# Graph-attention layers, then a binarized graph convolution with adjacency aggregation and normalization

A Trainium2 kernel in Tile, and a series of changes to it. Each change is traced through the code, then its result is given.

For each layer `project` transposes row tiles of the input on TensorE, forms values and most queries by seven-product block multiplication and key blocks by sums of the transposed tiles, and stores the operand blocks to DRAM through the GpSimd queue. `attention` then walks the `NQ * NQ` steps as a software pipeline: scores run `LOOK` steps ahead, followed by the column maximum, shift, exponential, running total, masking by the adjacency block and the value products, which accumulate in PSUM. In the last layer each half is also reduced to 0/1 signs about its row means, multiplied by the binary weights and later aggregated through fp8 adjacency blocks kept in `adj_d`; a count of adjacency entries other than 0 and 1 selects an exact branch. Short-lived SBUF tiles share the 33 slots of tag `s`, and smaller tags such as `adj_b` and `xr` have two. The order in which the code writes the instructions decides which reads and writes depend on which, and the generated semaphores enforce those dependencies and the reuse of slots.

## The inputs

The reference program's inputs, by name, type and shape:

~~~text
x: float32 [3327, 512]
adj: float32 [3327, 3327]
L0_gnn_W_stack: float32 [2, 512, 1024]
L1_gnn_weight: float32 [512, 512]
~~~

## The kernel

This version passes the check below. Parts that the changes do not touch are left out, as marked.

~~~python
from contextlib import ExitStack
import concourse.bass as bass
import concourse.tile as tile
from concourse import mybir
from concourse.bass import ts
from concourse.masks import make_identity
from concourse._compat import with_exitstack
F32 = mybir.dt.float32
F16 = mybir.dt.float16
F8 = mybir.dt.float8e4
BF16 = mybir.dt.bfloat16
I32 = mybir.dt.int32
AF = mybir.ActivationFunctionType
ALU = mybir.AluOpType
AX = mybir.AxisListType
PSUM = bass.MemoryType.PSUM
P = 128
CT = 4
CW = CT * P
HW = CW // 2
NEG_SLOPE = 0.01
EPS = 1e-5
FAR = -1e30
# ... lines 24 to 32 left out
):
    nc = tc.nc
    N, D = x.shape
    L = w_stack.shape[0]
    KD = D // P
    HD = D // 2
    NT = -(-N // P)
    NC = -(-NT // CT)
    NQ = NT // 2
    assert NT % 2 == 0 and D == 4 * P
    def rows(t):
        return min(P, N - t * P)
    def tiles_of(c):
        return range(c * CT, min(NT, (c + 1) * CT))
    def halves_of(c):
        return [g for g in (2 * c, 2 * c + 1) if g < NQ]
    def half_tiles(g):
        return (2 * g, 2 * g + 1)
    def half_cols(g):
        return g * HW, min(HW, N - g * HW)
    keep = ctx.enter_context(tc.tile_pool(name="keep", bufs=1))
    ring = ctx.enter_context(tc.tile_pool(name="ring", bufs=2))
    ops = ctx.enter_context(tc.tile_pool(name="ops", bufs=2))
    small = ctx.enter_context(tc.tile_pool(name="small", bufs=4))
    ps_ch = ctx.enter_context(tc.tile_pool(name="ps_ch", bufs=3, space=PSUM))
    ps_acc = ctx.enter_context(tc.tile_pool(name="ps_acc", bufs=4, space=PSUM))
    ps_tr = ctx.enter_context(tc.tile_pool(name="ps_tr", bufs=1, space=PSUM))
    LOOK = 2 * NQ + 4
    SBUFS = LOOK + 3
    def slot(shape, dtype, name):
        return ring.tile(shape, dtype, tag="s", bufs=SBUFS, name=name)
    ident = keep.tile([P, P], F32, name="ident")
    make_identity(nc, ident)
    ident_h = keep.tile([P, P], BF16, name="ident_h")
    nc.vector.tensor_copy(ident_h, ident)
    ones = keep.tile([P, P], F32, name="ones")
    nc.vector.memset(ones, 1.0)
    eps = keep.tile([P, 1], F32, name="eps")
    nc.vector.memset(eps, EPS)
    mv = keep.tile([P, NT, 2], F32, name="mv")
    nc.vector.memset(mv, 1.0)
    rstd = keep.tile([P, NT], F32, name="rstd")
    cnt = keep.tile([P, NQ * NQ], F32, name="cnt")
    nc.vector.memset(cnt, 0.0)
    pad = P - rows(NT - 1)
    there = keep.tile([P, 2], F32, name="there")
    nc.vector.reduce_sum(there[:, 0:1], ident[:, : P - pad], axis=AX.X)
    nc.vector.tensor_scalar(there[:, 1:2], there[:, 0:1], -1.0, -FAR, ALU.add, ALU.mult)
    wh = [keep.tile([P, 3, HD], F32, name=f"wh{q}") for q in range(NQ)]
    x1_d = tc.dram_tile([N, D], F32, name="x1_d")
    h_d = tc.dram_tile([N, D], F32, name="h_d")
    xw_d = tc.dram_tile([NT, P, D], F16, name="xw_d")
    adj_d = tc.dram_tile([NQ, P, NQ, 7, P], F8, name="adj_d")
    xs_d = [tc.dram_tile([NQ, P, 8, 2, P], F32, name=f"xs_d{l}") for l in range(L)]
    ws_d = [tc.dram_tile([NQ, P, 4, HD], F32, name=f"ws_d{l}") for l in range(L)]
    gs_d = [tc.dram_tile([NC, P, 7, 2, HW], F32, name=f"gs_d{l}") for l in range(L)]
    def load_rows(eng, dst, src, r):
        cut = r - r % 16
        if cut:
            eng.dma_start(out=dst[:cut], in_=src[:cut])
        if cut < r:
            eng.dma_start(out=dst[cut:r], in_=src[cut:r])
    def copy_out(n, dst, src):
        if n % 2:
            nc.scalar.copy(dst, src)
        else:
            nc.vector.tensor_copy(dst, src)
    S1, S2, A11, A12, A21, A22, S3, S4 = range(8)
    B11, B21, B22, T4, T1, T2, T3 = range(7)
    def seven(lane, name, multiply, c11, c12, c21, c22):
        pool, tag = lane
        bank, held = {}, {}
        def product(i, b, start):
            if start:
                bank[b] = pool.tile([P, HW], F32, tag=tag, name=f"p{b}_{name}")
            multiply(i, bank[b], start)
        def copied(i, b):
            if not held:
                two = slot([P, 2, HW], F32, f"h0_{name}"), slot([P, 2, HW], F32, f"h1_{name}")
                held.update(zip(("p1", "p5", "u2", "u3"), (t[:, e] for t in two for e in (0, 1))))
            nc.scalar.copy(held[i], bank[b])
        def add(to, a, b):
            nc.vector.tensor_tensor(to, a, b, ALU.add)
# ... lines 116 to 125 left out
    LEFT = dict(zip(range(1, 8), (A11, A12, S4, A22, S1, S2, S3)))
    RIGHT = dict(zip(range(1, 8), (B11, B21, B22, T4, T1, T2, T3)))
    def left_sums(a11, a12, a21, a22, s1, s2, s3, s4):
        nc.vector.tensor_tensor(s1, a21, a22, ALU.add)
        nc.vector.tensor_tensor(s2, s1, a11, ALU.subtract)
        nc.vector.tensor_tensor(s3, a11, a21, ALU.subtract)
        nc.vector.tensor_tensor(s4, a12, s2, ALU.subtract)
    def right_sums(b11, b12, b21, b22, t1, t2, t3, t4):
        nc.vector.tensor_tensor(t1, b12, b11, ALU.subtract)
        nc.vector.tensor_tensor(t2, b22, t1, ALU.subtract)
        nc.vector.tensor_tensor(t3, b22, b12, ALU.subtract)
        nc.vector.tensor_tensor(t4, b21, t2, ALU.subtract)
    def weave(*lists):
        at = [
            ((i + 0.5) / len(part), n, do)
            for n, part in enumerate(lists) for i, do in enumerate(part)
        ]
        for _, _, do in sorted(at, key=lambda e: e[:2]):
            do()
    ch_lane, acc_lane, tr_lane = (ps_ch, "ch"), (ps_acc, "acc"), (ps_tr, "tr")
    w_rows, wT, m_of, wsum_of = {}, {}, {}, {}
    def load_w(l, h):
        for k in range(KD):
            w_rows[l, h, k] = slot([P, D], F32, f"w{h}_{l}_{k}")
            nc.sync.dma_start(out=w_rows[l, h, k], in_=w_stack[l, ts(k, P), ts(h, D)])
    def transpose_w(l, h, k, lane):
        pool, tag = lane
        pt = pool.tile([P, D], F32, tag=tag, name=f"pwT_{l}_{h}_{k}")
        for d in range(KD):
            nc.tensor.transpose(pt[:, ts(d, P)], w_rows[l, h, d][:, ts(k, P)], ident)
        wT[l, h, k] = slot([P, D], F32, f"wTs_{l}_{h}_{k}")
        copy_out(k, wT[l, h, k], pt)
    def sums_w(l, k):
        if k == 0:
            wsum_of[l] = ops.tile([P, 4, 2, HD], F32, tag="gs", name=f"wsum_{l}")
        lo, hi = w_rows[l, 0, k], w_rows[l, 0, 2 + k]
        right_sums(
            lo[:, :HD], lo[:, HD:], hi[:, :HD], hi[:, HD:],
            *(wsum_of[l][:, i, k] for i in range(4)),
        )
    def product_m(l, lane):
        pm = {}
        def one(d, k):
            if k == 0:
                pool, tag = lane
                pm[d] = pool.tile([P, D], F32, tag=tag, name=f"pm_{l}_{d}")
            nc.tensor.matmul(
                pm[d], wT[l, 0, k][:, ts(d, P)], wT[l, 1, k], start=(k == 0), stop=(k == KD - 1)
            )
            if k == KD - 1:
                copy_out(d, m_of[l][d // 2][:, d % 2], pm[d])
        return [lambda d=d, k=k: one(d, k) for d in range(KD) for k in range(KD)]
    def project(l, pre):
        src = x if l == 0 else x1_d
        xTs, rows_of = {}, {}
        def load_x(c):
            rows_of[c] = []
            for t in tiles_of(c):
                xt = slot([P, D], F32, f"xr_{l}_{t}")
                load_rows(nc.sync, xt, src[t * P : t * P + rows(t), :], rows(t))
                rows_of[c].append(xt)
        def transpose_x(c, k, lane):
            if k == 0:
                xTs[c] = pre.tile([P, KD, CW], F32, tag="xT", bufs=2, name=f"xT_{l}_{c}")
            pool, tag = lane
            pt = pool.tile([P, CW], F32, tag=tag, name=f"pxt_{l}_{c}_{k}")
            w = 0
            for a, t in enumerate(tiles_of(c)):
                r = rows(t)
                nc.tensor.transpose(
                    pt[:, w : w + r], rows_of[c][a][:r, ts(k, P)], ident[:r, :r]
                )
                w += r
            if c:
                nc.scalar.copy(xTs[c][:, k, :w], pt[:, :w])
            else:
                copy_out(k, xTs[c][:, k, :w], pt[:, :w])
            n = len(tiles_of(c)) * P
            if w < n:
                nc.gpsimd.memset(xTs[c][:, k, w:n], 0.0)
        load_x(0)
        wa = pre.tile([P, KD, D], F32, tag="wa", bufs=1, name=f"wa_{l}")
# ... lines 208 to 214 left out
        for k in range(KD):
            transpose_x(0, k, acc_lane)
        if l == 0:
            for h in range(2):
                for k in range(KD):
                    transpose_w(l, h, k, (acc_lane, ch_lane)[h])
        if l == 0:
            for k in range(2):
# ... lines 223 to 225 left out
        wr = {B11: lo[:, :, :HD], B21: hi[:, :, :HD], B22: hi[:, :, HD:]}
        wr.update({i: wsum[:, e] for e, i in enumerate((T1, T2, T3, T4))})
        m = pre.tile([P, KD, D], F32, tag="m", bufs=1, name=f"m_{l}")
        if l == 0:
            m_of[l] = [m[:, 0:2], m[:, 2:4]]
        msum = pre.tile([P, 4, 2, HD], F32, tag="msum", bufs=1, name=f"msum_{l}")
        def left(lo, hi):
            of = {A11: lo[:, :, :HD], A12: hi[:, :, :HD], A21: lo[:, :, HD:], A22: hi[:, :, HD:]}
            of.update({i: msum[:, e] for e, i in enumerate((S1, S2, S3, S4))})
            return of
        ml = left(m[:, 0:2], m[:, 2:4])
        def keys(c, a):
# ... lines 238 to 241 left out
            s34 = slot([P, 2, 2, P], F32, f"s34_{l}_{q}")
            of = {
                A11: xT[:, 0:2, j1], A12: xT[:, 2:4, j1], A21: xT[:, 0:2, j2],
                A22: xT[:, 2:4, j2], S1: s12[:, 0], S2: s12[:, 1], S3: s34[:, 0],
                S4: s34[:, 1],
            }
            left_sums(*(of[i] for i in (A11, A12, A21, A22, S1, S2, S3, S4)))
            to = xs_d[l][q]
            for raw in (A11, A12, A21, A22):
                nc.gpsimd.dma_start(out=to[:, raw], in_=of[raw])
            nc.gpsimd.dma_start(out=to[:, S1 : S2 + 1], in_=s12)
            nc.gpsimd.dma_start(out=to[:, S3 : S4 + 1], in_=s34)
            return of
        def project_values(c, a, lane):
            q = c * CT // 2 + a
            of = {}
            b12 = slot([P, HD], F32, f"wb12_{l}_{q}")
            b11, b21, b22 = (wh[q][:, i] for i in range(3))
            def multiply(i, bank, start):
                for k in range(2):
                    nc.tensor.matmul(
                        bank, of[LEFT[i]][:, k], wr[RIGHT[i]][:, k],
                        start=(start and k == 0), stop=(k == 1), skip_group_check=True,
                    )
            def done():
                t12 = slot([P, 2, HD], F32, f"t12_{l}_{q}")
                t34 = slot([P, 2, HD], F32, f"t34_{l}_{q}")
                right_sums(b11, b12, b21, b22, t12[:, 0], t12[:, 1], t34[:, 0], t34[:, 1])
                nc.gpsimd.dma_start(out=ws_d[l][q][:, 0:2], in_=t12)
                nc.gpsimd.dma_start(out=ws_d[l][q][:, 2:4], in_=t34)
            return (
                [lambda: of.update(keys(c, a))]
                + seven(lane, f"wh_{l}_{q}", multiply, b11, b12, b21, b22) + [done]
            )
        def queries(c, lanes):
            xT = xTs[c]
            gs = {
                i: slot([P, 2, HW], F32, f"gsp_{l}_{c}_{i}")
                for i in (range(7) if len(halves_of(c)) == 2 else (B11, B21))
            }
            def store(*which):
                for i in which:
                    nc.gpsimd.dma_start(out=gs_d[l][c][:, i], in_=gs[i])
            if len(halves_of(c)) == 1:
                def one(e):
                    pg = ps_ch.tile([P, HW], F32, tag="ch", name=f"pg_{l}_{c}_{e}")
                    for k in range(KD):
                        nc.tensor.matmul(
                            pg, m[:, k, ts(e, P)], xT[:, k, :HW],
                            start=(k == 0), stop=(k == KD - 1),
                        )
                    copy_out(e, gs[B11 if e < 2 else B21][:, e % 2], pg)
                return (
                    None, [lambda e=e: one(e) for e in range(KD)] + [lambda: store(B11, B21)], []
                )
            b12 = slot([P, 2, HW], F32, f"b12_{l}_{c}")
            lo, hi = xT[:, 0:2], xT[:, 2:4]
            xr = {B11: lo[:, :, :HW], B21: hi[:, :, :HW], B22: hi[:, :, HW:]}
            for i in (T1, T2, T3, T4):
                xr[i] = slot([P, 2, HW], F32, f"xt_{l}_{c}_{i}")
            def sums():
                right_sums(xr[B11], lo[:, :, HW:], *(xr[i] for i in (B21, B22, T1, T2, T3, T4)))
            def multiply(et):
                def go(i, bank, start):
                    for k in range(2):
                        nc.tensor.matmul(
                            bank, ml[LEFT[i]][:, k, ts(et, P)], xr[RIGHT[i]][:, k],
                            start=(start and k == 0), stop=(k == 1), skip_group_check=True,
                        )
                return go
            def done():
                store(B11, B21, B22)
                right_sums(gs[B11], b12, *(gs[i] for i in (B21, B22, T1, T2, T3, T4)))
                store(T1, T2, T3, T4)
            one, two = (
                seven(lanes[et], f"g_{l}_{c}_{et}", multiply(et), gs[B11][:, et],
                      b12[:, et], gs[B21][:, et], gs[B22][:, et])
                for et in range(2)
            )
            return sums, one, two + [done]
        def sums_m():
            of = left(*m_of[l])
            left_sums(*(of[i] for i in (A11, A12, A21, A22, S1, S2, S3, S4)))
            if l > 0:
                for e in range(2):
                    nc.scalar.copy(m[:, 2 * e : 2 * e + 2], m_of[l][e])
        chains = {}
        def prepare(c):
            start, *chains[c] = queries(c, (ch_lane, ch_lane if c else acc_lane))
            if start:
                start()
        if l == 0:
            first, second = (project_values(0, a, ch_lane) for a in range(2))
            weave(product_m(l, acc_lane), first + second, [lambda: prepare(0)])
            sums_m()
        else:
            first, second = (
                project_values(0, a, lane) for a, lane in enumerate((ch_lane, acc_lane))
            )
            weave(first, second, [sums_m, lambda: prepare(0)])
        for c in range(NC):
            turns = []
            if c + 1 < NC:
                turns = [lambda k=k: transpose_x(c + 1, k, tr_lane) for k in range(KD)]
                turns.append(lambda: prepare(c + 1))
            if c + 2 < NC:
                load_x(c + 2)
            if c == 0:
                weave(*chains[c], turns)
            else:
                one, two = chains[c]
                pairs = []
                for a in range(len(tiles_of(c)) // 2):
                    pairs += project_values(c, a, acc_lane)
                weave(one + two, pairs, turns)
    bw = []
    def binary_weights():
        for k in range(KD):
            wt = ring.tile([P, D], F32, tag="h", name=f"wT_{k}")
            nc.sync.dma_start(out=wt, in_=weightT[ts(k, P), :])
            neg = ring.tile([P, D], BF16, tag="xr", name=f"neg_w_{k}")
            nc.vector.tensor_scalar(neg, wt, 0.0, None, ALU.is_lt)
            sg = keep.tile([P, D], BF16, name=f"bw_{k}")
            nc.vector.scalar_tensor_tensor(sg, wt, 0.0, neg, ALU.is_gt, ALU.subtract)
            bw.append(sg)
    def attention(l, att):
        last = l == L - 1
        steps = [(g, q) for g in range(NQ) for q in range(NQ)]
        ahead = [(c, q, s) for c in range(NC) for q in range(NQ) for s in range(2)]
        sc, top, total, off, adj, acc, gs, xs, ch = ({} for _ in range(9))
        asum, ws, out_ = {}, {}, {}
        WS = 3
        def load_gs(c, q):
            n = 7 if len(halves_of(c)) == 2 else B21 + 1
            gs[c] = ops.tile([P, 7, 2, HW], F32, tag="gs", bufs=2, name=f"gs_{l}_{c}")
            nc.sync.dma_start(out=gs[c][:, :n], in_=gs_d[l][c][:, :n])
        def load_xs(c, q):
            if len(halves_of(c)) == 2:
                groups = (S1, 4), (A22, 3)
            else:
                groups = (A11, 4),
            for i, (a, n) in enumerate(groups):
                t = ops.tile([P, 4 - i, 2, P], F32, tag=f"xs{i}", name=f"xs{i}_{l}_{c}_{q}")
                nc.sync.dma_start(out=t[:, :n], in_=xs_d[l][q][:, a : a + n])
                for e in range(n):
                    xs[c, q, a + e] = t[:, e]
        def product(c, q, bank, a, b, start):
            if start:
                ch[bank] = ps_ch.tile([P, HW], F32, tag="ch", name=f"p{bank}_{l}_{c}_{q}")
            for k in range(2):
                nc.tensor.matmul(
                    ch[bank], xs[c, q, a][:, k], gs[c][:, b, k],
                    start=(start and k == 0), stop=(k == 1), skip_group_check=True,
                )
        def scores(c, q, s):
# ... lines 397 to 402 left out
            def copied(name, bank):
                ch[name] = att.tile([P, HW], F32, tag=name, bufs=1, name=f"{name}_{l}_{c}_{q}")
                nc.scalar.copy(ch[name], ch[bank])
            def z1():
                product(c, q, "Z", A11, B11, True)
                copied("p1", "Z")
            def x2():
                product(c, q, "X", A12, B21, True)
            def add11():
                nc.vector.tensor_tensor(c11, ch["X"], ch["p1"], ALU.add)
            def z6():
                product(c, q, "Z", S2, T2, False)
                copied("u2", "Z")
            def y5():
                product(c, q, "Y", S1, T1, True)
                copied("p5", "Y")
            def z7():
                product(c, q, "Z", S3, T3, False)
                copied("u3", "Z")
            def add22():
                nc.vector.tensor_tensor(c22, ch["p5"], ch["u3"], ALU.add)
            def y3():
                product(c, q, "Y", S4, B22, False)
            def add12():
                nc.vector.tensor_tensor(c12, ch["Y"], ch["u2"], ALU.add)
            def z4():
                product(c, q, "Z", A22, T4, False)
                nc.scalar.copy(c21, ch["Z"])
            def direct(a, k):
                product(c, q, "D", (A11, A12, A21, A22)[2 * a + k], (B11, B21)[k], k == 0)
                if k:
                    nc.scalar.copy(lo[:, a], ch["D"])
            def maximum(i):
# ... lines 436 to 440 left out
                if q == 0:
                    top[i] = att.tile([P, 2, HW], F32, tag=f"top{i % 2}", bufs=1,
                                      name=f"top_{l}_{i}")
                    nc.vector.tensor_copy(top[i], t)
                else:
                    nc.vector.tensor_tensor(top[i], top[i], t, ALU.max)
            if s == 1:
                after.append((-0.05, lambda: maximum(mine[0])))
                if q == NQ - 1:
                    after.extend(column_max(c))
            if len(mine) == 1:
                return [(0.2, lambda: direct(s, 0)), (0.6, lambda: direct(s, 1))]
            if s == 0:
# ... lines 454 to 458 left out
        def column_max(c):
            n = len(tiles_of(c))
            mx = small.tile([P, CT], F32, tag="mx", name=f"mx_{l}_{c}")
            rep = [top[g][:, 1, ts(a, P)] for g in halves_of(c) for a in range(2)]
            def fold():
                for g in halves_of(c):
                    nc.vector.tensor_tensor(
                        top[g][:, 0], top[g][:, 0], top[g][:, 1], ALU.max
                    )
            def across():
                pt = ps_tr.tile([P, CT, P], F32, tag="tr", name=f"ptop_{l}_{c}")
                for i, g in enumerate(halves_of(c)):
                    for a in range(2):
                        nc.tensor.transpose(
# ... lines 473 to 477 left out
            def back():
                pb = ps_tr.tile([P, CW], F32, tag="tr", name=f"poff_{l}_{c}")
                for a in range(n):
                    nc.tensor.transpose(pb[:, ts(a, P)], rep[a], ident)
                for i, g in enumerate(halves_of(c)):
                    off[g] = att.tile([P, 1, HW], F32, tag=f"off{i}", bufs=1,
# ... lines 484 to 486 left out
        def load_adj(g, q):
            i0, n = half_cols(g)
            at = att.tile([P, 2, HW], F32, tag="adj", bufs=4, name=f"adj_{l}_{g}_{q}")
            adj[g, q] = at
            if n < HW:
                nc.gpsimd.memset(at[:, :, n:], 0.0)
            if rows(2 * q + 1) < P:
                nc.gpsimd.memset(at[:, 1], 0.0)
            if rows(2 * q + 1) == P:
                nc.sync.dma_start(
                    out=at[:, :, :n],
                    in_=adjT[2 * q * P : (2 * q + 2) * P, i0 : i0 + n].rearrange(
                        "(a p) i -> p a i", p=P
# ... lines 500 to 502 left out
            for a in range(2):
                j = 2 * q + a
                load_rows(
                    nc.sync, at[:, a, :n],
                    adjT[j * P : j * P + rows(j), i0 : i0 + n], rows(j),
                )
        def shift(g, q):
            s = sc[g, q]
            nc.vector.tensor_tensor(s, s, off[g].to_broadcast([P, 2, HW]), ALU.subtract)
        def exponential(g, q):
            nc.scalar.activation(sc[g, q], sc[g, q], AF.Exp)
        def running(g, q):
            if q == 0:
                total[g] = att.tile([P, 2, HW], F32, tag="total", name=f"total_{l}_{g}")
                nc.vector.tensor_copy(total[g], sc[g, q])
            else:
                nc.vector.tensor_tensor(total[g], total[g], sc[g, q], ALU.add)
        def masked(g, q):
            s = sc[g, q]
            nc.vector.tensor_tensor(s, s, adj[g, q], ALU.mult)
            sums(g, q, s)
        def halved(g, q):
            at = adj[g, q]
            t = att.tile([P, 7, P], F8, tag="adj_b", bufs=2, name=f"ab_{g}_{q}")
            adj[g, q, "b"] = t
            nc.scalar.copy(t[:, 0:2], at[:, :, :P], saturate=False)
            nc.scalar.copy(t[:, 2], at[:, 1, P:], saturate=False)
        def halved_sums(g, q):
            at, t = adj[g, q], adj[g, q, "b"]
            a11, a21, a12, a22 = (at[:, k, ts(i, P)] for k in range(2) for i in range(2))
            s1, s2, s3, s4 = (t[:, i] for i in range(3, 7))
            for to, a, b, op in (
                (s1, a21, a22, ALU.add), (s2, s1, a11, ALU.subtract),
                (s3, a11, a21, ALU.subtract), (s4, a12, s2, ALU.subtract),
            ):
                nc.vector.tensor_tensor(to, a, b, op, saturate=False)
        def keep_blocks(g, q):
            nc.gpsimd.dma_start(out=adj_d[g][:, q], in_=adj.pop((g, q, "b")))
        def exact(g, q):
            at = adj.pop((g, q))
            i = g * NQ + q
            nc.vector.scalar_tensor_tensor(
                at, at, 0.0, at, ALU.is_gt, ALU.not_equal, accum_out=cnt[:, i : i + 1],
            )
        def sums(g, q, s):
            t = att.tile([P, 3, P], F32, tag="as", bufs=3, name=f"as_{l}_{g}_{q}")
            a11, a21, a12, a22 = s[:, 0, :P], s[:, 0, P:], s[:, 1, :P], s[:, 1, P:]
            s2, s3, s4 = (t[:, i] for i in range(3))
            nc.gpsimd.tensor_tensor(s3, a11, a21, ALU.subtract)
            nc.gpsimd.tensor_tensor(a21, a21, a22, ALU.add)
            nc.gpsimd.tensor_tensor(s2, a21, a11, ALU.subtract)
            nc.gpsimd.tensor_tensor(s4, a12, s2, ALU.subtract)
            asum[g, q] = a11, a12, s2, s3, a21, s4, a22
        def load_ws(g, q):
            t = att.tile([P, 4, HD], F32, tag="ws", bufs=WS, name=f"ws_{l}_{g}_{q}")
            nc.sync.dma_start(out=t, in_=ws_d[l][q])
            ws[g, q] = t
        def values(g, q):
            sc.pop((g, q))
            a = asum.pop((g, q))
            t = ws.pop((g, q))
            w = wh[q]
            b = w[:, 0], w[:, 1], t[:, 1], t[:, 2], t[:, 0], w[:, 2], t[:, 3]
            if q == 0:
                acc[g] = [
                    ps_acc.tile([P, 2, HD], F32, tag="acc", name=f"acc_{l}_{g}_{i}")
                    for i in range(4)
                ]
            def one(i):
                nc.tensor.matmul(
                    acc[g][i // 2][:, i % 2], a[i], b[i],
                    start=(q == 0 and i % 2 == 0), stop=(q == NQ - 1), skip_group_check=True,
                )
# ... lines 576 to 579 left out
        def take_out(g, i):
            def s(name):
                out_[name] = att.tile([P, HD], F32, tag=f"o{name}", bufs=1,
                                      name=f"o{name}_{l}_{g}")
                return out_[name]
            if i == 1:
                out_[g] = [
                    ring.tile([P, D], F32, tag="h", name=f"h_{l}_{t}") for t in half_tiles(g)
# ... lines 588 to 602 left out
        def finish(g):
            sm = total[g][:, 0]
            nc.gpsimd.tensor_tensor(sm, sm, total[g][:, 1], ALU.add)
            pz = ps_tr.tile([P, 2, P], F32, tag="tr", name=f"pz_{l}_{g}")
            rz = small.tile([P, 2], F32, tag="rz", name=f"rz_{l}_{g}")
            hs = out_.pop(g)
            mine = half_tiles(g)
            held = {}
            def norm():
                for i in range(2):
                    nc.tensor.transpose(pz[:, i], sm[:, ts(i, P)], ident)
                nc.vector.reduce_sum(rz, pz, axis=AX.X)
                nc.vector.reciprocal(rz, rz)
            def fetch(i):
                t = mine[i]
                span = slice(t * P, t * P + rows(t))
                for name, src in (("xres", x1_d), ("x0", x)) if last else (("xres", x),):
                    xr = ring.tile([P, D], F32, tag="xr", name=f"{name}_{l}_{t}")
                    load_rows(nc.sync, xr, src[span, :], rows(t))
                    held[i, name] = xr
            def residual(i):
                t, hh = mine[i], hs[i]
                r = rows(t)
                span = slice(t * P, t * P + r)
                nc.vector.scalar_tensor_tensor(
                    hh[:r], hh[:r], rz[:r, i : i + 1], held[i, "xres"][:r], ALU.mult, ALU.add
                )
                nc.vector.scalar_tensor_tensor(
                    hh[:r], hh[:r], NEG_SLOPE, hh[:r], ALU.mult, ALU.max
                )
                if last:
                    nc.vector.tensor_tensor(hh[:r], hh[:r], held[i, "x0"][:r], ALU.add)
                load_rows(nc.gpsimd, h_d[span, :] if last else x1_d[span, :], hh, r)
            def sign(i):
                t, hh = mine[i], hs[i]
                r = rows(t)
                st = small.tile([P, 6], F32, tag="bn", name=f"bn_{t}")
                nc.vector.bn_stats(st[:r], hh[:r])
                nc.vector.bn_aggr(mv[:r, t, :], st[:r])
                ba = held[i] = att.tile([P, D], BF16, tag="ba", bufs=1, name=f"ba_{t}")
                nc.vector.tensor_scalar(ba[:r], hh[:r], mv[:r, t, 0:1], None, ALU.is_gt)
            def turn(i):
                r = rows(mine[i])
                pt = ps_tr.tile([P, KD, P], BF16, tag="tr", name=f"pbt_{mine[i]}")
                for k in range(KD):
                    nc.tensor.transpose(pt[:, k, :r], held[i][:r, ts(k, P)], ident_h[:r, :r])
                held[i] = att.tile([P, KD, P], BF16, tag="baT", bufs=1, name=f"baT_{mine[i]}")
                nc.scalar.copy(held[i][:, :, :r], pt[:, :, :r])
            def linear(i):
                t = mine[i]
                r = rows(t)
                pw = ps_tr.tile([P, D], F32, tag="tr", name=f"pxw_{t}")
                for k in range(KD):
                    nc.tensor.matmul(
                        pw[:r], held[i][:, k, :r], bw[k], start=(k == 0), stop=(k == KD - 1)
                    )
                if g == NQ - 1:
                    nc.scalar.copy(xw[t][:r], pw[:r])
                    return
                xh = att.tile([P, D], F16, tag="ba", bufs=1, name=f"xwh_{t}")
                nc.scalar.copy(xh[:r], pw[:r])
                load_rows(nc.gpsimd, xw_d[t], xh, r)
            fetch(0)
            fetch(0)
            if not last:
                return [norm, lambda: residual(0), lambda: fetch(1), lambda: None,
                        lambda: residual(1)]
            return [
                norm, lambda: residual(0), lambda: (sign(0), fetch(1)), lambda: turn(0),
                lambda: linear(0), lambda: residual(1), lambda: sign(1), lambda: turn(1),
                lambda: linear(1),
            ]
        if last:
            binary_weights()
        else:
            end = len(ahead) - LOOK
            early = {}
            for h in range(2):
# ... lines 681 to 685 left out
            def begin_m():
                m_of[l + 1] = [
                    ops.tile([P, 2, D], F32, tag="xs0", name=f"m{e}_{l + 1}") for e in range(2)
                ]
            for k in range(2):
                early[end - 2 + k].append((0.8, lambda k=k: sums_w(l + 1, k)))
            n = len(steps) - end - 2
            early[end + 2] = [(0.2, begin_m)]
            for i, do in enumerate(product_m(l + 1, ch_lane)):
                early.setdefault(end + 2 + i * n // (KD * KD), []).append(
                    (0.3 + 0.4 * (i % 2), do)
                )
        first = NQ * (NQ - 4)
        mine = [i for i, e in enumerate(steps) if e[1] % L == l]
        room = [i for i, e in enumerate(steps[:first]) if e[1] % L != l][2:]
        late = [i for i in mine if i >= first]
        blocks = {i: steps[i] for i in mine if i < first}
        blocks.update(
            {room[n * len(room) // len(late)]: steps[i] for n, i in enumerate(late)}
        )
        later, after = [], []
        for v in range(-LOOK - 4, len(steps)):
            u = v + LOOK
            if 0 <= v + WS - 1 < len(steps):
                load_ws(*steps[v + WS - 1])
            if 0 <= v + 4 < len(steps):
                load_adj(*steps[v + 4])
                if blocks.get(v + 4, steps[v + 4]) != steps[v + 4]:
                    load_adj(*blocks[v + 4])
            for lead, load in ((2, load_xs), (4, load_gs)):
                if 0 <= u + lead < len(ahead):
                    c, q, h = ahead[u + lead]
                    if h == 0 and (lead == 2 or q == 0):
                        load(c, q)
            work, after = after, []
            if 0 <= v + 3 < len(steps):
                s3 = steps[v + 3]
                work += [(0.0, lambda: shift(*s3)), (0.12, lambda: exponential(*s3))]
            if 0 <= v + 2 < len(steps):
                s2 = steps[v + 2]
                work += [(0.01, lambda: running(*s2)), (0.4, lambda: masked(*s2))]
                of = blocks.get(v + 2)
                if of:
                    work += [
                        (-0.1, lambda: halved(*of)), (0.6, lambda: halved_sums(*of)),
                        (0.62, lambda: exact(*of)),
                    ]
                    after.append((0.05, lambda of=of: keep_blocks(*of)))
            if later:
                work += [(0.7, later.pop(0))]
            if 0 <= u < len(ahead):
                work += scores(*ahead[u])
            if v >= 0:
                work += values(*steps[v])
            if not last:
                work += early.get(v, [])
            for _, do in sorted(work, key=lambda e: e[0]):
                do()
            if v >= 0 and steps[v][1] == NQ - 1:
                later += finish(steps[v][0])
            if last:
                load_products(v)
        if not last:
            for do in later:
                do()
            return
        fill = [
            (g, b, p, i) for g in range(2) for b in range(3) for p in range(EARLY)
            for i in BANKS[b]
        ]
        for n, do in zip((4, 16, 48, 8, 12, 12, 12, 8, 8), later):
            do()
            for e in fill[:n]:
                aggregate(*e)
            fill = fill[n:]
        for e in fill:
            aggregate(*e)
        finale(att)
    JL = 2
    NS = -(-NQ // JL)
    EARLY = NQ - 2
    XH = NT // 2
    BANKS = (0, 1), (2, 3), (4, 5), (6,)
    BLOCKS = 0, 1, 4, 5, 3, 6, 2
    xw, xw_tiles, xt, ah, po = {}, [], {}, {}, {}
    def load_products(v):
        first = NQ * (NQ - 3), NQ * NQ - 16
        if v in first:
            xh = ops.tile([P, XH, D], F16, tag="gs", name=f"xw_{len(xw_tiles)}")
            xw_tiles.append(xh)
            for a in range(XH):
                xw[len(xw)] = xh[:, a]
        if v == first[1] and rows(NT - 1) < P:
            nc.gpsimd.memset(xw[NT - 1], 0.0)
# ... lines 780 to 784 left out
        p = v - NQ * (NQ - 1) - 2
        if 0 <= p < EARLY:
            product_sums(p)
        n = v - NQ * NQ + 3 * NS
        if 0 <= n < 3 * NS:
            load_aggregate(*divmod(n, NS))
    def product_sums(p):
        x1, x2 = xw[2 * p], xw[2 * p + 1]
        xt[p] = wh[p].bitcast(F16).rearrange("p a n -> p (a n)")[:, : 4 * HD].rearrange(
            "p (i n) -> p i n", i=4
        )
        right_sums(x1[:, :HD], x1[:, HD:], x2[:, :HD], x2[:, HD:], *(xt[p][:, i] for i in range(4)))
    def load_aggregate(g, s):
        n = min(JL, NQ - s * JL)
        t = slot([P, JL, 7, P], F8, f"ahl_{g}_{s}")
        nc.sync.dma_start(out=t[:, :n], in_=adj_d[g][:, s * JL : s * JL + n])
        for p in range(n):
            ah[g, s * JL + p] = t[:, p]
    def aggregate(g, b, p, i):
        if p == 0 and i == BANKS[b][0]:
            pool, tag = (ps_acc, "acc") if g % 2 else (ps_ch, "ch") if b < 3 else (ps_tr, "tr")
            po[g, b] = pool.tile([P, 2, HD], F32, tag=tag, name=f"agg_{g}_{b}")
        x1, x2, t = xw[2 * p], xw[2 * p + 1], xt[p]
        of = x1[:, :HD], x2[:, :HD], t[:, 1], t[:, 2], t[:, 0], x2[:, HD:], t[:, 3]
        nc.tensor.matmul(
            po[g, b][:, i % 2], ah[g, p][:, BLOCKS[i]], of[i],
            start=(p == 0 and i % 2 == 0), stop=(p == NQ - 1), skip_group_check=True,
        )
    def finale(att):
        g0 = NQ - 1
        c_of, h_of, tmp, out_of = {}, {}, {}, {}
        nmean = small.tile([P, NT], F32, tag="nmean", bufs=1, name="nmean")
        bad = small.tile([P, 1], F32, tag="bad", name="bad")
        flag = small.tile([1, 1], F32, tag="flag", name="flag")
        flag_i = small.tile([1, 1], I32, tag="flag_i", name="flag_i")
        def constants():
            nc.scalar.activation(rstd, mv[:, :, 1], AF.Sqrt, bias=eps)
            nc.vector.reciprocal(rstd, rstd)
            nc.vector.tensor_scalar(nmean, mv[:, :, 0], -1.0, None, ALU.mult)
        def load_h(g):
            for t in half_tiles(g):
                h = h_of[t] = att.tile([P, D], F32, tag="adj", bufs=4, name=f"ho_{t}")
                load_rows(nc.sync, h, h_d[t * P : t * P + rows(t), :], rows(t))
        def standard(t):
            h = h_of[t][: rows(t)]
            r = rows(t)
            nc.scalar.activation(h, h, AF.Identity, bias=nmean[:r, t : t + 1])
            nc.scalar.activation(h, h, AF.Identity, scale=rstd[:r, t : t + 1])
        def take_out(g, b):
            def s(name):
                tmp[name] = att.tile([P, HD], F32, tag=f"o{name}", bufs=1, name=f"a{name}_{g}")
                return tmp[name]
            if b == 0:
                c_of[g] = [ring.tile([P, D], F32, tag="h", name=f"c_{t}") for t in half_tiles(g)]
# ... lines 839 to 846 left out
            elif b == 2:
# ... lines 848 to 850 left out
                nc.vector.tensor_tensor(c12, k[:, 1], c12, ALU.add)
            else:
                nc.vector.tensor_tensor(hi[:, :HD], k[:, 0], tmp["u3"], ALU.add)
        def moments(t, c, tag=""):
# ... lines 855 to 857 left out
            st = small.tile([P, 6], F32, tag="bn", name=f"bo{tag}_{t}")
            nc.vector.bn_stats(st[:r], h)
            m2 = small.tile([P, 2], F32, tag="mv2", name=f"mo{tag}_{t}")
            nc.vector.bn_aggr(m2[:r], st[:r])
            rs = small.tile([P, 1], F32, tag="rs", name=f"rs{tag}_{t}")
            nc.scalar.activation(rs[:r], m2[:r, 1:2], AF.Sqrt, bias=eps[:r])
            out_of[t] = m2, rs
        def scaled(t, eng):
            r = rows(t)
            h = h_of[t][:r]
            m2, rs = out_of[t]
            nc.vector.reciprocal(rs[:r], rs[:r])
            nc.vector.tensor_scalar(h, h, m2[:r, 0:1], rs[:r], ALU.subtract, ALU.mult)
            load_rows(eng, out[t * P : t * P + r, :], h, r)
        def check():
            nc.vector.reduce_max(bad, cnt, axis=AX.X)
            pb = ps_tr.tile([1, P], F32, tag="tr", name="pbad")
            nc.tensor.transpose(pb, bad, ident)
            nc.vector.reduce_max(flag, pb, axis=AX.X)
            nc.vector.tensor_copy(flag_i, flag)
        constants()
        for p in range(EARLY, NQ):
            product_sums(p)
        load_h(0)
        for g in range(NQ):
            todo = [
                (b, p, i) for b in range(4) for p in range(NQ) for i in BANKS[b]
                if g > 1 or b == 3 or p >= EARLY
            ]
            work = [
                ((n + 0.5) / len(todo), lambda e=e: aggregate(g, *e))
                for n, e in enumerate(todo)
            ]
            done = {b: (n + 1) / len(todo) for n, (b, p, i) in enumerate(todo)}
            t1, t2 = half_tiles(g)
            if g + 3 < NQ:
# ... lines 894 to 896 left out
            if g + 1 < NQ:
                work.append((0.5, lambda: load_h(g + 1)))
            work += [(0.1, lambda: standard(t1)), (0.4, lambda: standard(t2))]
            if g == NQ - 2:
                work.append((0.95, check))
            if g < NQ - 1:
                for b in range(3):
                    work.append((done[b] + 0.02, lambda b=b: take_out(g, b)))
                work += [(0.98, lambda: moments(t1, c_of[g][0]))]
            if g > 0:
# ... lines 907 to 911 left out
                ]
            for _, do in sorted(work, key=lambda e: e[0]):
                do()
        inexact = nc.values_load(flag_i[0:1, 0:1], min_val=0, max_val=2 * CW)
        with tc.If(inexact < 1) as cmp:
# ... lines 917 to 924 left out
        with cmp.Else():
            for t in range(NT):
                r = rows(t)
                pf = ps_acc.tile([P, D], F32, tag="acc", name=f"aggf_{t}")
                for j in range(NT):
                    at = slot([P, P], F32, f"af_{t}_{j}")
                    load_rows(
                        nc.sync, at[:, :r],
                        adjT[j * P : j * P + rows(j), t * P : t * P + r], rows(j),
                    )
                    xf = slot([P, D], F32, f"xwf_{t}_{j}")
                    nc.vector.tensor_copy(xf[: rows(j)], xw[j][: rows(j)])
                    nc.tensor.matmul(
                        pf[:r], at[: rows(j), :r], xf[: rows(j)],
                        start=(j == 0), stop=(j == NT - 1),
                    )
                h = h_of[t] = att.tile([P, D], F32, tag="adj", bufs=4, name=f"hf_{t}")
# ... lines 942 to 945 left out
    for l in range(L):
        with tc.tile_pool(name=f"pre{l}", bufs=1, reuse_waits="tile") as pre:
            with tc.manual_schedule():
                project(l, pre)
        with tc.tile_pool(name=f"att{l}", bufs=2, reuse_waits="tile") as att:
            with tc.manual_schedule():
                attention(l, att)
_OUTS = [((3327, 512), "float32")]
def kernel(**inputs):
# ... lines 955 to 959 left out
    laid = {
        "x": inputs["x"],
        "adjT": _np.asarray(inputs["adj"]).T,
        "w_stack": inputs["L0_gnn_W_stack"],
        "weightT": _np.asarray(inputs["L1_gnn_weight"]).T,
# ... lines 965 to 967 left out
    for name, a in laid.items():
        a = _np.ascontiguousarray(a)
        arrays[f"in_{name}_dram"] = a
        args.append(nc.dram_tensor(f"in_{name}_dram", a.shape, _mybir.dt.from_np(a.dtype), kind="ExternalInput").ap())
    for i, (shape, dtype) in enumerate(_OUTS):
        dt = _mybir.dt.from_np(_np.dtype(dtype))
        args.append(nc.dram_tensor(f"out_{i}_dram", shape, dt, kind="ExternalOutput").ap())
# ... lines 975 to 979 left out
~~~

## The check

Each version is built for the chip and then run in the instruction-level simulator with its race detector on. The run must end, and the outputs must be finite and agree with the reference within bounds. A version can fail by a data race (a PSUM bank conflict among them), a semaphore race, a deadlock, NaN or inf, wrong values, a read of memory that it has not written, or a refusal by the build. The simulator fills memory that was never written with NaN and refuses most reads of bytes that still belong to an earlier tile. Tile gives a tile its slot at its first write; tiles of one tag take their slots in the order in which the code first writes them, while other ready work may be reordered; a deadlock over slots is found when the kernel is built.

## Change 1, to the kernel above

This one passes the check and is taken as given; some later changes start from it.

~~~diff
--- before.py
+++ after.py
@@ -325,7 +325,7 @@
             if l > 0:
                 for e in range(2):
                     nc.scalar.copy(m[:, 2 * e : 2 * e + 2], m_of[l][e])
-        chains = {}
+        chains, pairs_of, rest = {}, {}, []
         def prepare(c):
             start, *chains[c] = queries(c, (ch_lane, ch_lane if c else acc_lane))
             if start:
~~~

## Change 2, to the kernel above

~~~diff
--- before.py
+++ after.py
@@ -663,7 +663,6 @@
                 nc.scalar.copy(xh[:r], pw[:r])
                 load_rows(nc.gpsimd, xw_d[t], xh, r)
             fetch(0)
-            fetch(0)
             if not last:
                 return [norm, lambda: residual(0), lambda: fetch(1), lambda: None,
                         lambda: residual(1)]
~~~

The change removes one of the two consecutive `fetch(0)` calls in `finish`, so the rows for the first tile of a half are loaded once. Two things are to be checked: whether `held` has every entry that `residual(0)` reads, and whether the `xr` tiles, written in their new rotation over the ring's slots, each get a slot whose earlier readers have finished.

`fetch(0)` loops over its sources and sets `held[0, "xres"]`, and with `last` also `held[0, "x0"]`. `load_rows` fills rows `[:r]`, in one copy for 128 rows or as 112 and 15 for 127. The removed call set the same keys from the same `span`. `residual(0)`, the second entry of the returned list, reads these keys over `[:r]`, so the call that stays supplies all of them.

Tag `xr` has `bufs=2`. In a layer that is not the last, a fetch writes one tile, and the order `fetch(0)`, `residual(0)`, `fetch(1)`, `residual(1)` leaves one tile pending at a time. In the last layer a fetch writes two tiles and fills both slots, and `fetch(1)` is third in the list, behind `residual(0)`, the only reader of the first pair.

`later.pop(0)` takes one entry per trip, and `finish` recurs every `NQ` = 13 trips against at most nine entries. Each `residual(1)` is therefore written before the next `fetch(0)`, and the load into a reused slot waits for its reads.

Verdict: it passes the check.

Result: the version passed the check.

## Change 3, on top of change 1

~~~diff
--- before.py
+++ after.py
@@ -330,6 +330,7 @@
             start, *chains[c] = queries(c, (ch_lane, ch_lane if c else acc_lane))
             if start:
                 start()
+                rest.append(chains[c][1].pop())
         if l == 0:
             first, second = (project_values(0, a, ch_lane) for a in range(2))
             weave(product_m(l, acc_lane), first + second, [lambda: prepare(0)])
@@ -343,17 +344,23 @@
             turns = []
             if c + 1 < NC:
                 turns = [lambda k=k: transpose_x(c + 1, k, tr_lane) for k in range(KD)]
-                turns.append(lambda: prepare(c + 1))
+                pairs_of[c + 1] = project_values(c + 1, 0, acc_lane)
+                turns += [pairs_of[c + 1].pop(0), lambda: prepare(c + 1)]
+            turns = rest + turns
+            rest = []
             if c + 2 < NC:
                 load_x(c + 2)
             if c == 0:
                 weave(*chains[c], turns)
             else:
                 one, two = chains[c]
-                pairs = []
-                for a in range(len(tiles_of(c)) // 2):
+                pairs = pairs_of[c]
+                for a in range(1, len(tiles_of(c)) // 2):
                     pairs += project_values(c, a, acc_lane)
+                rest.append(pairs.pop())
                 weave(one + two, pairs, turns)
+        for do in rest:
+            do()
     bw = []
     def binary_weights():
         for k in range(KD):
@@ -522,13 +529,14 @@
             nc.vector.tensor_tensor(s, s, adj[g, q], ALU.mult)
             sums(g, q, s)
         def halved(g, q):
-            at = adj[g, q]
-            t = att.tile([P, 7, P], F8, tag="adj_b", bufs=2, name=f"ab_{g}_{q}")
-            adj[g, q, "b"] = t
+            at, t = adj[g, q], adj[g, q, "b"]
             nc.scalar.copy(t[:, 0:2], at[:, :, :P], saturate=False)
             nc.scalar.copy(t[:, 2], at[:, 1, P:], saturate=False)
         def halved_sums(g, q):
-            at, t = adj[g, q], adj[g, q, "b"]
+            at = adj[g, q]
+            t = adj[g, q, "b"] = att.tile(
+                [P, 7, P], F8, tag="adj_b", bufs=2, name=f"ab_{l}_{g}_{q}"
+            )
             a11, a21, a12, a22 = (at[:, k, ts(i, P)] for k in range(2) for i in range(2))
             s1, s2, s3, s4 = (t[:, i] for i in range(3, 7))
             for to, a, b, op in (
@@ -663,7 +671,6 @@
                 nc.scalar.copy(xh[:r], pw[:r])
                 load_rows(nc.gpsimd, xw_d[t], xh, r)
             fetch(0)
-            fetch(0)
             if not last:
                 return [norm, lambda: residual(0), lambda: fetch(1), lambda: None,
                         lambda: residual(1)]
@@ -727,10 +734,10 @@
                 of = blocks.get(v + 2)
                 if of:
                     work += [
-                        (-0.1, lambda: halved(*of)), (0.6, lambda: halved_sums(*of)),
-                        (0.62, lambda: exact(*of)),
+                        (0.6, lambda: halved_sums(*of)), (0.62, lambda: exact(*of)),
+                        (0.61, lambda: halved(*of)),
                     ]
-                    after.append((0.05, lambda of=of: keep_blocks(*of)))
+                    after.append((0.5, lambda of=of: keep_blocks(*of)))
             if later:
                 work += [(0.7, later.pop(0))]
             if 0 <= u < len(ahead):
@@ -753,8 +760,10 @@
             (g, b, p, i) for g in range(2) for b in range(3) for p in range(EARLY)
             for i in BANKS[b]
         ]
-        for n, do in zip((4, 16, 48, 8, 12, 12, 12, 8, 8), later):
+        for e, (n, do) in enumerate(zip((4, 16, 48, 8, 12, 12, 12, 8, 8), later)):
             do()
+            if e == 6:
+                product_sums(EARLY)
             for e in fill[:n]:
                 aggregate(*e)
             fill = fill[n:]
@@ -876,8 +885,7 @@
             nc.vector.reduce_max(flag, pb, axis=AX.X)
             nc.vector.tensor_copy(flag_i, flag)
         constants()
-        for p in range(EARLY, NQ):
-            product_sums(p)
+        product_sums(NQ - 1)
         load_h(0)
         for g in range(NQ):
             todo = [
~~~

The change defers closing steps of `queries` and `project_values` through `rest`, lets `halved_sums` allocate the `adj_b` tile ahead of `halved`, drops a `fetch(0)`, and moves `product_sums(EARLY)` earlier. Two things are to be checked: whether each `done` taken from `chains[c][1]` runs after the products that fill `gs` and `b12`, and whether `keep_blocks` stores a tile with all seven blocks written.

`rest.append(chains[c][1].pop())` takes `done` off the chain inside `prepare`. `prepare(0)` runs in the weave ahead of `for c in range(NC):`, so `rest` already holds chunk 0's `done` when trip 0 executes `turns = rest + turns`. Those seven entries then enter `weave(*chains[c], turns)` together with the chains that fill chunk 0's `gs`.

`weave` sorts by `(i + 0.5) / len(part)`, which puts `done` at 0.5 / 7 = 0.07. `gs[B11][:, et]` sums products 1 and 2 of seven, as `add11` does for the scores; even with 14 entries in a chain the second entry would stand at 1.5 / 14 = 0.11. `store(B11, B21, B22)` thus issues its DMA from `gs[B11]` ahead of the tile's writes. The tile has no slot yet, its bytes belong to another tile, and the read is refused; a chip would store stale bytes.

`halved_sums` at 0.6 allocates its tile and writes blocks 3 to 6, `halved` at 0.61 adds 0 to 2 to that tile, and `keep_blocks` follows at 0.5 of the next trip. All seven blocks are written there, and `project` precedes `attention` in any case.

Verdict: it reads memory that it has not written, or goes out of bounds.

Result: the version read memory that it had not written, or went out of bounds.

~~~text
RuntimeError: Attempt to read data for sbuf tensor gsp_0_0_0_307 (id: 60) accessed memory that's potentially conflicting with
  - s12_0_1_323 (line 63, id: 72)
~~~

## Change 4, on top of change 1

~~~diff
--- before.py
+++ after.py
@@ -343,17 +343,23 @@
             turns = []
             if c + 1 < NC:
                 turns = [lambda k=k: transpose_x(c + 1, k, tr_lane) for k in range(KD)]
-                turns.append(lambda: prepare(c + 1))
+                pairs_of[c + 1] = project_values(c + 1, 0, acc_lane)
+                turns += [pairs_of[c + 1].pop(0), lambda: prepare(c + 1)]
+            turns = rest + turns
+            rest = [chains[c][1].pop()] if chains[c][1] else []
             if c + 2 < NC:
                 load_x(c + 2)
             if c == 0:
                 weave(*chains[c], turns)
             else:
                 one, two = chains[c]
-                pairs = []
-                for a in range(len(tiles_of(c)) // 2):
+                pairs = pairs_of[c]
+                for a in range(1, len(tiles_of(c)) // 2):
                     pairs += project_values(c, a, acc_lane)
+                rest.append(pairs.pop())
                 weave(one + two, pairs, turns)
+        for do in rest:
+            do()
     bw = []
     def binary_weights():
         for k in range(KD):
@@ -528,7 +534,10 @@
             nc.scalar.copy(t[:, 0:2], at[:, :, :P], saturate=False)
             nc.scalar.copy(t[:, 2], at[:, 1, P:], saturate=False)
         def halved_sums(g, q):
-            at, t = adj[g, q], adj[g, q, "b"]
+            at = adj[g, q]
+            t = adj[g, q, "b"] = att.tile(
+                [P, 7, P], F8, tag="adj_b", bufs=2, name=f"ab_{l}_{g}_{q}"
+            )
             a11, a21, a12, a22 = (at[:, k, ts(i, P)] for k in range(2) for i in range(2))
             s1, s2, s3, s4 = (t[:, i] for i in range(3, 7))
             for to, a, b, op in (
@@ -663,7 +672,6 @@
                 nc.scalar.copy(xh[:r], pw[:r])
                 load_rows(nc.gpsimd, xw_d[t], xh, r)
             fetch(0)
-            fetch(0)
             if not last:
                 return [norm, lambda: residual(0), lambda: fetch(1), lambda: None,
                         lambda: residual(1)]
@@ -727,10 +735,10 @@
                 of = blocks.get(v + 2)
                 if of:
                     work += [
-                        (-0.1, lambda: halved(*of)), (0.6, lambda: halved_sums(*of)),
-                        (0.62, lambda: exact(*of)),
+                        (0.6, lambda: halved_sums(*of)), (0.62, lambda: exact(*of)),
+                        (0.61, lambda: halved(*of)),
                     ]
-                    after.append((0.05, lambda of=of: keep_blocks(*of)))
+                    after.append((0.5, lambda of=of: keep_blocks(*of)))
             if later:
                 work += [(0.7, later.pop(0))]
             if 0 <= u < len(ahead):
@@ -753,8 +761,10 @@
             (g, b, p, i) for g in range(2) for b in range(3) for p in range(EARLY)
             for i in BANKS[b]
         ]
-        for n, do in zip((4, 16, 48, 8, 12, 12, 12, 8, 8), later):
+        for e, (n, do) in enumerate(zip((4, 16, 48, 8, 12, 12, 12, 8, 8), later)):
             do()
+            if e == 6:
+                product_sums(EARLY)
             for e in fill[:n]:
                 aggregate(*e)
             fill = fill[n:]
@@ -876,8 +886,7 @@
             nc.vector.reduce_max(flag, pb, axis=AX.X)
             nc.vector.tensor_copy(flag_i, flag)
         constants()
-        for p in range(EARLY, NQ):
-            product_sums(p)
+        product_sums(NQ - 1)
         load_h(0)
         for g in range(NQ):
             todo = [
~~~

The change defers closing steps of each chunk through `rest`, allocates an `adj_b` tile in `halved_sums`, runs `halved` after it, drops a `fetch(0)`, and moves `product_sums(EARLY)` earlier. Two things are to be checked: whether the deferred steps leave the `s` ring enough free slots for the next chunk, and whether the tile that `keep_blocks` takes from `adj` has all seven blocks written.

`rest = [chains[c][1].pop()] if chains[c][1] else []` stands before chunk c's weave, so its `done` runs in the next trip, behind all its products. Live in ring `s` at that point are eight row tiles, three `gs` blocks, `b12`, one `wb12`, four `xt` sums and the key sums `s12` and `s34`: 19. `T1` to `T4`, `t12` and `t34` make 25, and two `held` tiles for each of the two chains woven there make 29 of `SBUFS` = 33. The deferred stores then free their sources, so the ring suffices.

In `attention`, `halved_sums` at 0.6 allocates an `adj_b` tile, writes blocks 3 to 6 and sets `adj[g, q, "b"]`. `halved` at 0.61 still executes its own `att.tile(...)`, replaces that entry by `adj[g, q, "b"] = t`, and writes blocks 0 to 2 of the second tile.

`keep_blocks`, at 0.5 of the next trip, pops the tile of `halved` and its DMA reads all seven blocks. Blocks 3 to 6, 512 bytes per partition, were never written in that tile, so the read fails at the first block kept.

Verdict: it reads memory that it has not written, or goes out of bounds.

Result: the version read memory that it had not written, or went out of bounds.

~~~text
RuntimeError: Attempt to read data for sbuf tensor ab_0_0_2200 (id: 401) accessed memory that's potentially conflicting with
  - msum_0_245 (line 231, id: 51)
~~~

## Change 5, to the kernel above

~~~diff
--- before.py
+++ after.py
@@ -528,7 +528,10 @@
             nc.scalar.copy(t[:, 0:2], at[:, :, :P], saturate=False)
             nc.scalar.copy(t[:, 2], at[:, 1, P:], saturate=False)
         def halved_sums(g, q):
-            at, t = adj[g, q], adj[g, q, "b"]
+            at = adj[g, q]
+            t = adj[g, q, "b"] = att.tile(
+                [P, 7, P], F8, tag="adj_b", bufs=2, name=f"ab_{l}_{g}_{q}"
+            )
             a11, a21, a12, a22 = (at[:, k, ts(i, P)] for k in range(2) for i in range(2))
             s1, s2, s3, s4 = (t[:, i] for i in range(3, 7))
             for to, a, b, op in (
~~~

The change makes `halved_sums` allocate a tile with tag `adj_b` and store it in `adj[g, q, "b"]`, where it previously took the tile found there. Two things are to be checked: whether the tile that `keep_blocks` stores to `adj_d` has all seven blocks written, and whether the two `adj_b` slots suffice for the tiles that `halved` and `halved_sums` write.

`halved` runs at -0.1: it allocates an `adj_b` tile, stores it as `adj[g, q, "b"]`, and its two `nc.scalar.copy` calls write `t[:, 0:2]` and `t[:, 2]`. `halved_sums` runs at 0.6 of the same trip, calls `att.tile` again and puts the new tile under the same key. Its loop writes `t[:, i] for i in range(3, 7)`, blocks 3 to 6 of the new tile only.

`keep_blocks`, at 0.05 of the next trip, pops the new tile, and its DMA to `adj_d[g][:, q]` reads all `[P, 7, P]`. Blocks 0 to 2, the first 384 bytes of each partition in fp8, were written in the other tile. In this one they hold whatever occupied that memory before, so the read is refused at the first block kept. A chip would store stale bytes as adjacency blocks.

The slots themselves suffice. The tile of `halved` has no reader and is free after its two copies, and the tile of `halved_sums` is read by a store written at 0.05, ahead of the next `halved_sums` at 0.6.

Verdict: it reads memory that it has not written, or goes out of bounds.

Result: the version read memory that it had not written, or went out of bounds.

~~~text
RuntimeError: Attempt to read data for sbuf tensor ab_0_0_0_2198 (id: 401) accessed memory that's potentially conflicting with
  - m_0_244 (line 228, id: 50)
~~~
